# A change to a kernel

A Trainium2 kernel in raw Bass. Each change is traced through the code before it is run; then its result is given, and at the end why.

## The inputs

From the reference program:

~~~python
kernel_name = 'mk_seq_postln_d1_jaxref_r4_0ffbc5'
_drawn_inputs = setup_inputs
def setup_inputs(seed: int=0):
    np.random.seed(seed)
    _w = jnp.asarray
    def _L0_attn_setup():
        import math
        import jax, jax.numpy as jnp
        import numpy as np
        NUM_HEAD = 16
        EMB = 512
        HEAD_DIM = EMB // NUM_HEAD
        B, T = (2, 512)
        def get_slopes(n):
            start = 2 ** (-2 ** (-(math.log2(n) - 3)))
            return np.array([start * start ** i for i in range(n)], dtype=np.float32)
        key = jax.random.key(seed)
        ks = jax.random.split(key, 5)
        x = jax.random.normal(ks[0], (B, T, EMB), jnp.float32)
        def w(k, scale=0.02):
            return jax.random.normal(k, (EMB, EMB), jnp.float32) * scale
        return {'x': x, 'Wq': w(ks[1]), 'bq': jnp.zeros((EMB,), jnp.float32), 'Wk': w(ks[2]), 'bk': jnp.zeros((EMB,), jnp.float32), 'Wv': w(ks[3]), 'bv': jnp.zeros((EMB,), jnp.float32), 'Wo': w(ks[4], scale=0.02 / math.sqrt(24)), 'bo': jnp.zeros((EMB,), jnp.float32)}
    _L0_attn_in = _L0_attn_setup()
    def _L0_ffn_setup():
        import jax, jax.numpy as jnp
        import numpy as np
        D_MODEL = 512
        D_FF = 2048
        N_EXPERTS = 4
        B, S = (2, 512)
        key = jax.random.key(seed)
        ks = jax.random.split(key, 6)
        scale = 0.02
        return {'hidden_states': jax.random.normal(ks[0], (B, S, D_MODEL), dtype=jnp.float32), 'Wr': jax.random.normal(ks[1], (D_MODEL, N_EXPERTS), dtype=jnp.float32) * scale, 'br': jnp.zeros((N_EXPERTS,), dtype=jnp.float32), 'Wg': jax.random.normal(ks[2], (N_EXPERTS, D_MODEL, D_FF), dtype=jnp.float32) * scale, 'Wu': jax.random.normal(ks[3], (N_EXPERTS, D_MODEL, D_FF), dtype=jnp.float32) * scale, 'Wd': jax.random.normal(ks[4], (N_EXPERTS, D_FF, D_MODEL), dtype=jnp.float32) * scale}
    _L0_ffn_in = _L0_ffn_setup()
    _d = {'L0_attn_x': _L0_attn_in['x'], 'L0_attn_Wq': _L0_attn_in['Wq'], 'L0_attn_bq': _L0_attn_in['bq'], 'L0_attn_Wk': _L0_attn_in['Wk'], 'L0_attn_bk': _L0_attn_in['bk'], 'L0_attn_Wv': _L0_attn_in['Wv'], 'L0_attn_bv': _L0_attn_in['bv'], 'L0_attn_Wo': _L0_attn_in['Wo'], 'L0_attn_bo': _L0_attn_in['bo'], 'L0_ffn_Wr': _L0_ffn_in['Wr'], 'L0_ffn_br': _L0_ffn_in['br'], 'L0_ffn_Wg': _L0_ffn_in['Wg'], 'L0_ffn_Wu': _L0_ffn_in['Wu'], 'L0_ffn_Wd': _L0_ffn_in['Wd']}
    _x0 = _d['L0_attn_x']
    _d['L0_attn_x'] = jax.random.normal(jax.random.fold_in(jax.random.key(seed), 1), (4, 512, 512), dtype=_x0.dtype)
    del _x0
    return _d
def setup_inputs(seed=0):
    import zlib
    import numpy as np
    out = dict(_drawn_inputs(seed))
    spreads = {'L0_attn_bq': (0.0, 0.8),
     'L0_attn_bk': (0.0, 0.8),
     'L0_attn_bv': (0.0, 0.8),
     'L0_attn_bo': (0.0, 0.1),
     'L0_ffn_br': (0.0, 0.394)}
    factors = {'L0_attn_Wq': 8.0, 'L0_attn_Wk': 8.0, 'L0_attn_Wv': 4.601, 'L0_attn_Wo': 3.733}
    for name, (base, spread) in spreads.items():
        noise = np.random.default_rng([zlib.crc32(name.encode()), seed]).standard_normal(out[name].shape)
        drawn = base * np.exp(spread * noise) if base else spread * noise
        out[name] = jnp.asarray(drawn.astype(out[name].dtype))
    for name, factor in factors.items():
        out[name] = (out[name] * factor).astype(out[name].dtype)
    return out
~~~

## The kernel

This version passes the check below. Parts that the changes do not touch are left out, as marked.

~~~python
import math
from collections import deque
from contextlib import ExitStack
import numpy as np
import concourse.bass as bass
from concourse import mybir
F32 = mybir.dt.float32
F32R = mybir.dt.float32r
I32 = mybir.dt.int32
U32 = mybir.dt.uint32
ALU = mybir.AluOpType
ACT = mybir.ActivationFunctionType
AX_X = mybir.AxisListType.X
P = 128
NB, SEQ, D = 4, 512, 512
NH = 16
HD = D // NH
GH = P // HD
KT = D // P
QT = SEQ // P
NG = NB * (NH // GH)
GPB = NH // GH
NT = NB * QT
NE, FF = 4, 2048
NS = NT + NE - 1
NC = FF // P
ROW = D + 4
TRASH = 4095
EPS = 1e-5
MASKED = -1e30
C_FULL, C_SLOT, C_TOKEN, C_QSCALE = 0, NT, NT + NS, NT + NS + NT
N_SMALL = C_QSCALE + KT
class Signal:
    def __init__(self, ctx, nc, name):
        self.sem = ctx.enter_context(nc.semaphore(name))
        self.value = 0
class Lane:
    def __init__(self):
        self.steps = []
        self.waited = {}
    def wait(self, *tickets):
        for signal, value in tickets:
            if self.waited.get(signal, 0) < value:
                self.waited[signal] = value
                self.steps.append(lambda eng, s=signal.sem, v=value: eng.wait_ge(s, v))
    def run(self, make, signal=None, by=1):
        if signal is None:
            self.steps.append(make)
            return None
        self.steps.append(lambda eng: make(eng).then_inc(signal.sem, by))
        signal.value += by
        return (signal, signal.value)
    def emit(self, eng):
        for step in self.steps:
            step(eng)
class Map:
    def __init__(self, nc, at):
        self.nc, self.at = nc, (at + 31) // 32 * 32
    def put(self, name, shape, dtype):
        t = self.nc.alloc_sbuf_tensor_at(name, shape, dtype, offset=self.at)
        self.at += (4 * int(np.prod(shape[1:])) + 31) // 32 * 32
        return t
def slopes():
    start = 2 ** (-2 ** (-(math.log2(NH) - 3)))
    return [float(np.float32(start * start ** i)) for i in range(NH)]
def build(nc, x, Wq, bq, Wk, bk, Wv, bv, Wo, bo, Wr, br, Wg, Wu, Wd,
          c_ident, c_dist, c_before, c_small, c_qscale, out):
    SLOPE = slopes()
    xs_dram = nc.dram_tensor("xs_scratch", (NS * P, ROW), F32, kind="Internal").ap()
# ... lines 70 to 72 left out
    with ExitStack() as ctx:
        ctx.enter_context(nc.allow_non_contiguous_dma(reason="small vectors laid across partitions"))
        def signal(name):
            return Signal(ctx, nc, name)
        banks = [ctx.enter_context(nc.psum_tensor(f"bank{i}", [P, 512], F32)) for i in range(8)]
        pe, act, dve, pool, sp = (Lane() for _ in range(5))
        base = nc._sbuf_addr_for_side("left")
        keep = Map(nc, base)
        ident = keep.put("ident", [P, P], F32)
        small = keep.put("small", [P, N_SMALL], F32)
        logits = keep.put("logits", [P, NT, NE], F32)
# ... lines 84 to 90 left out
        mhalf = keep.put("mhalf", [P, 1], F32)
        x1_map = Map(nc, keep.at)
        x1 = x1_map.put("x1", [P, NT, ROW], F32)
        w_raw = Map(nc, keep.at).put("w_raw", [P, 4, KT, D], F32)
        p1 = Map(nc, x1_map.at)
        WK, WQ, WV, WO = range(4)
        w_hi = p1.put("w_hi", [P, 4, KT, D], F32R)
        w_lo = p1.put("w_lo", [P, 4, KT, D], F32R)
        dist = p1.put("dist", [P, SEQ], F32)
        x_tok = p1.put("x_tok", [P, 2, QT, D], F32)
        xT_hi = p1.put("xT_hi", [P, KT, SEQ], F32R)
        xT_lo = p1.put("xT_lo", [P, KT, SEQ], F32R)
        qk_hi = p1.put("qk_hi", [P, 2, 2, SEQ], F32R)
        qk_lo = p1.put("qk_lo", [P, 2, 2, SEQ], F32R)
        vT = p1.put("vT", [P, SEQ], F32)
        v = p1.put("v", [P, 2, QT, GH, 2 * HD], F32R)
        route = Map(nc, p1.at).put("route", [P, 12, NT, NE], F32)
        scores = p1.put("scores", [P, 2, SEQ], F32)
        probs = p1.put("probs", [P, 2, SEQ], F32)
        pT_hi = p1.put("pT_hi", [P, 2, SEQ], F32R)
        pT_lo = p1.put("pT_lo", [P, 2, SEQ], F32R)
        o_tok = p1.put("o_tok", [P, 2, QT, D], F32)
        oT_hi = p1.put("oT_hi", [P, KT, P], F32R)
        oT_lo = p1.put("oT_lo", [P, KT, P], F32R)
        res = p1.put("res", [P, D], F32)
        x1T = p1.put("x1T", [P, KT, P], F32)
        bo_row = p1.put("bo_row", [P, D], F32)
        pv_hi = p1.put("pv_hi", [P, 2, GH, HD], F32)
        pv_sum = p1.put("pv_sum", [P, 2, GH, HD], F32)
        bias_col = p1.put("bias_col", [P, 3, GPB], F32)
        wr = p1.put("wr", [P, KT, NE], F32)
        br_row = p1.put("br_row", [P, NE], F32)
        neg_max = p1.put("neg_max", [P, 4], F32)
        row_sum = p1.put("row_sum", [P, 2, GH], F32)
        row_inv = p1.put("row_inv", [P, 2, GH], F32)
        qscale = p1.put("qscale", [P, D], F32)
        before = p1.put("before", [P, P], F32)
        ones = p1.put("ones", [P, P], F32)
        filler_row = p1.put("filler_row", [P, ROW], F32)
        assert p1.at <= nc._sbuf_addr_for_side("right"), p1.at
        s_x = [signal(f"x_loaded{i}") for i in range(2)]
        s_w = [signal(f"w_loaded{i}") for i in range(4)]
        s_const, s_const2 = signal("constants_loaded"), signal("late_constants_loaded")
        s_fill = signal("scratch_prefilled")
        s_pool = signal("pool_setup")
        s_whi, s_wlo = signal("w_hi_done"), signal("w_lo_done")
        s_scores, s_biased, s_exp = signal("scores_done"), signal("biased_done"), signal("exp_done")
        s_pT, s_pThi, s_pTlo = signal("pT_done"), signal("pT_hi_done"), signal("pT_lo_done")
        s_pv, s_pvhi, s_pvsum, s_o = signal("pv_done"), signal("pv_hi_copied"), signal("pv_summed"), signal("o_done")
        s_inv = signal("row_inverse_done")
        s_side = signal("side_products_done")
        s_side_act, s_side_dve, s_side_pool = signal("side_act"), signal("side_dve"), signal("side_pool")
        s_route = signal("route_dve")
        T = {}
        def load(dst, src, sig, lane=sp):
            return lane.run(lambda e: e.dma_start(dst, src), sig, 16)
        def load_x(b):
            return load(x_tok[:, b % 2, :, :], x_rows[b], s_x[b % 2])
        T["x", 0] = load_x(0)
        for t, src in ((ident[:, :], c_ident), (small[:, :], c_small)):
            load(t, src, s_const)
        for n, vec in enumerate((bk, bq, bv)):
# ... lines 153 to 164 left out
        pool.run(lambda e: e.memset(ones[:, :], 1.0), s_pool)
        T["zero"] = pool.run(lambda e: e.memset(filler_row[:, :], 0.0), s_pool)
        pool.wait(T["zero"])
        T["fill"] = pool.run(lambda e: e.memset(filler_row[:, D + 1:D + 2], float(TRASH)), s_pool)
        pool.wait(T["const2"])
        T["bq"] = pool.run(lambda e: e.tensor_tensor(bias_col[:, 1, :], bias_col[:, 1, :],
# ... lines 171 to 176 left out
        for s in range(NS):
            T["scratch"] = load(xs_rows[:, s, :], filler_row[:, :], s_fill)
        def split_weight(n, hi_lane, lo_lane, need):
            hi_lane.wait(need)
            if hi_lane is act:
                T["whi", n] = act.run(lambda e: e.activation(w_hi[:, n, :, :], w_raw[:, n, :, :], ACT.Copy), s_whi)
            else:
                T["whi", n] = pool.run(lambda e: e.tensor_copy(w_hi[:, n, :, :], w_raw[:, n, :, :]), s_pool)
            lo_lane.wait(T["whi", n], need)
            sig = s_wlo if lo_lane is dve else s_pool
            T["wlo", n] = lo_lane.run(lambda e: e.tensor_tensor(
                w_lo[:, n, :, :], w_raw[:, n, :, :], w_hi[:, n, :, :].bitcast(F32), ALU.subtract), sig)
# ... lines 189 to 191 left out
        def flush():
            for job, bank, done in side["after"]:
                side["free"][bank] = job["read"](side_banks[bank], done)
                side["later"].extend(job.get("later", []))
            side["after"] = []
        def flush_later(n=None):
            while side["later"] and (n is None or n > 0):
                side["later"].popleft()()
                n = None if n is None else n - 1
        def ticket(*key):
            key = key if len(key) > 1 else key[0]
            if key not in T:
                flush()
            if key not in T:
                flush_later()
            return T[key]
        def side_work(budget):
            while budget > 0 and (side["left"] or queue):
                if not side["left"]:
                    job = queue.popleft()
                    bank = side["n"] % 2
                    side["n"] += 1
                    if any(b == bank for _, b, _ in side["after"]):
                        flush()
                    pe.wait(*side["free"][bank])
                    pe.wait(*[ticket(*k) for k in job["need"]])
                    side.update(job=job, bank=bank, left=list(job["matmuls"]))
                cost, make = side["left"].pop(0)
                bank = side["bank"]
                last = not side["left"]
                done = pe.run(lambda e, m=make, t=side_banks[bank]: m(e, t), s_side if last else None)
                budget -= cost
                if last:
                    T[side["job"]["name"]] = done
                    side["after"].append((side["job"], bank, done))
        def queued_cost():
            return sum(c for c, _ in side["left"]) + sum(c for j in queue for c, _ in j["matmuls"])
        def transposes(src):
            return [(53, lambda e, t, j=j: e.transpose(t[:, j * P:(j + 1) * P], src(j), ident[:, :]))
                    for j in range(4)]
        def hi_lo_products(st_hi, st_lo, mv_hi, mv_lo, ns):
            steps = [(a, b, k) for k in range(KT) for a, b in ((st_hi, mv_hi), (st_lo, mv_hi), (st_hi, mv_lo))]
            return [(ns, lambda e, t, a=a, b=b, k=k, n=n: e.matmul(t[:, :], a(k), b(k), start=(n == 0),
                                                                   stop=(n == len(steps) - 1)))
                    for n, (a, b, k) in enumerate(steps)]
        def split_read(hi, lo, key, hi_wait, lo_wait):
            def read(bank, done):
                act.wait(done, *hi_wait())
                T[key + ("hi",)] = a = act.run(lambda e: e.activation(hi, bank[:, :], ACT.Copy), s_side_act)
                dve.wait(a, *lo_wait())
                T[key + ("lo",)] = b = dve.run(lambda e: e.tensor_tensor(lo, bank[:, :], hi.bitcast(F32),
                                                                         ALU.subtract), s_side_dve)
                return [a, b]
            return read
        def xT_job(b, k):
            free = (lambda: [T["VT", b * GPB - 1]]) if b else (lambda: [])
            return {"name": ("xT", b, k), "need": [("x", b), ("const",)],
                    "matmuls": transposes(lambda j: x_tok[:, b % 2, j, k * P:(k + 1) * P]),
                    "read": split_read(xT_hi[:, k, :], xT_lo[:, k, :], ("xT", b, k), free, free)}
        def project_job(kind, g):
# ... lines 252 to 255 left out
            def read(bank, done):
                if kind == "VT":
                    act.wait(done, *([T["V", g - 1]] if g else []))
                    T["vT", g] = a = act.run(lambda e: e.activation(vT[:, :], bank[:, :], ACT.Identity, bias=bias),
                                             s_side_act)
# ... lines 261 to 274 left out
        def v_job(g):
            def read(bank, done):
                src = bank[:, :].rearrange("p (j h d) -> p j h d", j=QT, h=GH)
                hi, lo = v[:, g % 2, :, :, 0:HD], v[:, g % 2, :, :, HD:2 * HD]
                free = [T["pv_group", g - 2]] if g >= 2 else []
                act.wait(done, *free)
                a = act.run(lambda e: e.activation(hi, src, ACT.Copy), s_side_act)
                dve.wait(a, *free)
                T["v", g] = d = dve.run(lambda e: e.tensor_tensor(lo, src, hi.bitcast(F32), ALU.subtract), s_side_dve)
                return [a, d]
            return {"name": ("V", g), "need": [("vT", g)],
                    "matmuls": transposes(lambda j: vT[:, j * P:(j + 1) * P]), "read": read}
        def oT_job(t):
            b, i = divmod(t, QT)
            free = (lambda: [T["OP", t - 1]]) if t else (lambda: [])
            return {"name": ("OT", t), "need": [("o", b * GPB + m, i) for m in range(GPB)],
                    "matmuls": transposes(lambda k: o_tok[:, b % 2, i, k * P:(k + 1) * P]),
                    "read": split_read(oT_hi[:, :, :].rearrange("p k n -> p (k n)"),
                                       oT_lo[:, :, :].rearrange("p k n -> p (k n)"), ("OT", t), free, free)}
        def layer_norm(src, dst, slot, sig, free=()):
            def moments():
                dve.wait(T["ln_in", slot])
                a = dve.run(lambda e: e.bn_stats(stats[:, slot % 2, :], src), sig)
                dve.wait(a)
                a = dve.run(lambda e: e.bn_aggr(mv[:, slot % 2, :], stats[:, slot % 2, :]), sig)
                pool.wait(a)
                a = pool.run(lambda e: e.tensor_scalar(rstd[:, slot % 2, 0:1], mv[:, slot % 2, 1:2], EPS, None,
                                                       ALU.add), s_side_pool)
                pool.wait(a, T["mhalf"])
                T["rstd", slot] = pool.run(lambda e: e.tensor_tensor(rstd[:, slot % 2, 1:2], rstd[:, slot % 2, 0:1],
                                                                     mhalf[:, :], ALU.pow), s_side_pool)
            def normalise():
                dve.wait(T["rstd", slot], *free)
                T["ln", slot] = dve.run(lambda e: e.tensor_scalar(
                    dst, src, mv[:, slot % 2, 0:1], rstd[:, slot % 2, 1:2], ALU.subtract, ALU.mult), sig)
# ... lines 310 to 313 left out
            def read(bank, done):
                dve.wait(done, T["x+bo", b])
                T["ln_in", t] = T["res", t] = a = dve.run(lambda e: e.tensor_tensor(
                    res[:, :], bank[:, :], x_tok[:, b % 2, i, :], ALU.add), s_side_dve)
                return [a]
# ... lines 319 to 324 left out
        def x1T_job(t):
            def read(bank, done):
                act.wait(done, *([T["logit", t - 1]] if t else []))
                T["x1T", t] = a = act.run(lambda e: e.activation(x1T[:, :, :].rearrange("p k n -> p (k n)"),
                                                                 bank[:, :], ACT.Copy), s_side_act)
                return [a]
            return {"name": ("x1t", t), "need": [("ln", t)],
                    "matmuls": transposes(lambda k: x1[:, t, k * P:(k + 1) * P]), "read": read}
        def logit_job(t):
            def read(bank, done):
                dve.wait(done)
                T["logits", t] = a = dve.run(lambda e: e.tensor_tensor(logits[:, t, :], bank[:, 0:NE], br_row[:, :],
                                                                       ALU.add), s_side_dve)
                return [a]
            return {"name": ("logit", t), "need": [("x1T", t)],
                    "matmuls": [(107, lambda e, bank, k=k: e.matmul(bank[:, 0:NE], x1T[:, k, :], wr[:, k, :],
                                                                    start=(k == 0), stop=(k == KT - 1)))
                                for k in range(KT)], "read": read}
        units = [(g, i, h) for g in range(NG) for i in range(QT) for h in range(GH)]
        def unit_scores(u):
            g, i, h = units[u]
            rows, width = slice(h * HD, (h + 1) * HD), (i + 1) * P
            bank = banks[u % 2]
            pe.wait(ticket("Q", g, "lo"), ticket("K", g, "lo"))
            if u >= 2:
                pe.wait(T["biased", u - 2])
            q, k = slice(i * P, (i + 1) * P), slice(0, width)
            for n, (a, c) in enumerate(((qk_hi, qk_hi), (qk_lo, qk_hi), (qk_hi, qk_lo))):
                T["s", u] = pe.run(lambda e, n=n, a=a, c=c: e.matmul(
                    bank[:, 0:width], a[rows, g % 2, 1, q], c[rows, g % 2, 0, k], start=(n == 0), stop=(n == 2)),
                    s_scores if n == 2 else None)
            if i == QT - 1 and h == GH - 1:
                T["scores", g] = T["s", u]
            dve.wait(T["s", u], T["const2"])
            if u >= 2:
                dve.wait(T["exp", u - 2])
            T["biased", u] = dve.run(lambda e: e.tensor_tensor_reduce(
                out=scores[:, u % 2, 0:width], in0=bank[:, 0:width], in1=dist[:, SEQ - width:SEQ],
                scale=-SLOPE[(g % GPB) * GH + h], scalar=3e38, op0=ALU.add, op1=ALU.min,
                accum_out=neg_max[:, u % 4:u % 4 + 1]), s_biased)
            act.wait(T["biased", u])
            if u >= 2:
                act.wait(T["pT", u - 2])
            q2 = (g * QT + i) % 2
            if h == 0 and g * QT + i >= 2:
                act.wait(T["inv", g * QT + i - 2])
            T["exp", u] = act.run(lambda e: e.activation(
                probs[:, u % 2, 0:width], scores[:, u % 2, 0:width], ACT.Exp, scale=-1.0,
                bias=neg_max[:, u % 4:u % 4 + 1], accum_out=row_sum[:, q2, h:h + 1]), s_exp)
        def unit_transpose(u):
            g, i, h = units[u]
            width = (i + 1) * P
            bank = banks[2 + u % 2]
            pe.wait(T["exp", u])
            if u >= 2:
                pe.wait(T["pThi", u - 2], T["pTlo", u - 2])
            for j in range(i + 1):
                T["pT", u] = pe.run(lambda e, j=j: e.transpose(
                    bank[:, j * P:(j + 1) * P], probs[:, u % 2, j * P:(j + 1) * P], ident[:, :]),
                    s_pT if j == i else None)
            hi, lo = pT_hi[:, u % 2, 0:width], pT_lo[:, u % 2, 0:width]
            free = [T["pv", u - 2]] if u >= 2 else []
            act.wait(T["pT", u], *free)
            T["pThi", u] = act.run(lambda e: e.activation(hi, bank[:, 0:width], ACT.Copy), s_pThi)
            dve.wait(T["pThi", u], *free)
            T["pTlo", u] = dve.run(lambda e: e.tensor_tensor(lo, bank[:, 0:width], hi.bitcast(F32),
                                                             ALU.subtract), s_pTlo)
        def unit_values(u):
            g, i, h = units[u]
            qi = g * QT + i
            bank = banks[4 + qi % 2]
            pe.wait(T["pTlo", u], ticket("v", g))
            if h == 0 and qi >= 2:
                pe.wait(T["pvsum", qi - 2])
            for j in range(i + 1):
                blk = slice(j * P, (j + 1) * P)
                pe.run(lambda e, j=j, blk=blk: e.matmul(
                    bank[:, h * 2 * HD:(h + 1) * 2 * HD], pT_hi[:, u % 2, blk], v[:, g % 2, j, h, :],
                    start=(j == 0), stop=False))
                T["pv", u] = pe.run(lambda e, j=j, blk=blk: e.matmul(
                    bank[:, h * 2 * HD:h * 2 * HD + HD], pT_lo[:, u % 2, blk], v[:, g % 2, j, h, 0:HD],
                    start=False, stop=(j == i)), s_pv if j == i else None)
            if i == QT - 1 and h == GH - 1:
                T["pv_group", g] = T["pv", u]
            if h < GH - 1:
                return
            parts = bank[:, 0:2 * P].rearrange("p (h s d) -> p h s d", h=GH, s=2)
            act.wait(T["pv", u])
            if qi >= 2:
                act.wait(T["pvsum", qi - 2])
            T["pvhi", qi] = act.run(lambda e: e.activation(pv_hi[:, qi % 2, :, :], parts[:, :, 0, :], ACT.Copy), s_pvhi)
            dve.wait(T["exp", u])
            if qi >= 2:
                dve.wait(T["o", (qi - 2) // QT, (qi - 2) % QT])
            T["inv", qi] = dve.run(lambda e: e.reciprocal(row_inv[:, qi % 2, :], row_sum[:, qi % 2, :]), s_inv)
            dve.wait(T["pvhi", qi])
            T["pvsum", qi] = dve.run(lambda e: e.tensor_tensor(pv_sum[:, qi % 2, :, :], parts[:, :, 1, :],
                                                               pv_hi[:, qi % 2, :, :], ALU.add), s_pvsum)
            b, m = divmod(g, GPB)
            pool.wait(T["pvsum", qi], T["inv", qi])
            if b >= 2:
                pool.wait(ticket("OT", (b - 2) * QT + i))
            T["o", g, i] = pool.run(lambda e: e.tensor_tensor(
                o_tok[:, b % 2, i, m * P:(m + 1) * P].rearrange("p (h d) -> p h d", h=GH), pv_sum[:, qi % 2, :, :],
                row_inv[:, qi % 2, :].unsqueeze(2).to_broadcast([P, GH, HD]), ALU.mult), s_o)
        split_weight(WK, act, dve, T["w", WK])
        for k in range(KT):
            queue.append(xT_job(0, k))
        side_work(1e9)
        flush()
        queue.append(project_job("K", 0))
        T["wq_ready"] = T["wq"]
# ... lines 437 to 446 left out
        def add_bias_to_x(b):
            pool.wait(*[T["xT", b, k] for k in range(KT)])
            for j in range(QT):
                T["x+bo", b] = pool.run(lambda e, j=j: e.tensor_tensor(
                    x_tok[:, b % 2, j, :], x_tok[:, b % 2, j, :], bo_row[:, :], ALU.add), s_side_pool)
            if b + 1 < NB and b >= 1:
                pass
        add_bias_to_x(0)
        lazy = deque()
        for u in range(len(units) + 2):
            if u < len(units):
                g, i, h = units[u]
                step = i * GH + h
                if step == 0:
                    side_work(1e9 if queue else 0)
                    if g + 1 < NG:
                        for kind in ("K", "Q", "VT"):
                            queue.append(project_job(kind, g + 1))
                        queue.append(v_job(g + 1))
                        if (g + 2) % GPB == 0 and g + 2 < NG:
                            b = (g + 2) // GPB
                            for k in range(KT):
                                queue.append(xT_job(b, k))
                    if g % GPB == 0 and g:
                        b = g // GPB - 1
                        lazy.extend(range(b * QT, (b + 1) * QT))
                if lazy and step % 8 == 4:
                    t = lazy.popleft()
                    queue.extend((oT_job(t), o_project_job(t), x1T_job(t), logit_job(t)))
                unit_scores(u)
            if 1 <= u <= len(units):
                unit_transpose(u - 1)
            flush()
            flush_later(2)
            if u < len(units):
                side_work(queued_cost() / (GH * QT - step))
            if u >= 2:
                unit_values(u - 2)
            if u < len(units) and step == GH * QT - 1:
                if g % GPB == 2 and g // GPB + 1 < NB:
                    b = g // GPB + 1
                    side_work(1e9)
                    flush()
                    add_bias_to_x(b)
                if g % GPB == 1 and g // GPB >= 1 and g // GPB + 1 < NB:
                    b = g // GPB + 1
                    if b >= 2:
                        sp.wait(ticket("res", (b - 2) * QT + QT - 1))
                        T["x", b] = load_x(b)
        lazy.extend(range(NT - QT, NT))
        while lazy:
            t = lazy.popleft()
            queue.extend((oT_job(t), o_project_job(t), x1T_job(t), logit_job(t)))
        side_work(1e9)
        flush()
        flush_later()
        def rt(n):
            return route[:, n, :, :]
        def r_op(make, *waits):
            dve.wait(*waits)
            t = dve.run(make, s_route)
            dve.wait(t)
            return t
        EQ, DIFF, EXPD, HOT, FREE_, RANK, TOT, SCAN_A, SCAN_B, POS, TILES, TMP = range(12)
# ... lines 511 to 525 left out
        pe.wait(T["hot"])
        pe.run(lambda e: e.matmul(banks[0][:, 0:NT * NE], before[:, :], hot, start=True, stop=True))
        T["rank"] = pe.run(lambda e: e.matmul(banks[1][:, 0:NT * NE], ones[:, :], hot, start=True, stop=True), s_side)
        bank_te = [banks[n][:, 0:NT * NE].rearrange("p (t e) -> p t e", e=NE) for n in range(2)]
        r_op(lambda e: e.tensor_copy(rt(TOT), bank_te[1]), T["rank"])
        r_op(lambda e: e.tensor_copy(rt(SCAN_A), bank_te[1]))
# ... lines 532 to 553 left out
        r_op(lambda e: e.tensor_reduce(past_sum, past, AX_X, ALU.add))
        T["slot_expert"] = r_op(lambda e: e.tensor_scalar(slot_expert[:, :], past_sum, float(2 * P), None, ALU.mult))
        r_op(lambda e: e.tensor_tensor(rt(POS), rt(src), rt(TOT), ALU.subtract))
        r_op(lambda e: e.tensor_tensor(rt(POS), rt(POS), bank_te[0], ALU.add))
# ... lines 558 to 561 left out
        r_op(lambda e: e.tensor_reduce(route[:, TMP, :, 1], rt(EXPD), AX_X, ALU.add))
        r_op(lambda e: e.reciprocal(x1[:, :, D], route[:, TMP, :, 1]))
        T["rows_ready"] = r_op(lambda e: e.tensor_copy(x1[:, :, D + 1], small[:, C_TOKEN:C_TOKEN + NT]))
        r_op(lambda e: e.memset(x1[:, :, D + 2:D + 4], 0.0))
        s_scatter = signal("rows_scattered")
        pool.wait(T["position"], (s_route, s_route.value), T["scratch"])
        for t in range(NT):
            T["scattered"] = pool.run(lambda e, t=t: e.indirect_dma_start(
                out=xs_dram, out_offset=bass.IndirectOffsetOnAxis(ap=position[:, t:t + 1].bitcast(U32), axis=0),
                in_=x1[:, t, :], in_offset=None, bounds_check=NS * P - 1, oob_is_err=False), s_scatter, 16)
        p2 = Map(nc, x1_map.at)
        y = p2.put("y", [P, NS, D], F32)
        xsT_hi = p2.put("xsT_hi", [P, NS, KT, P], F32R)
        xsT_lo = p2.put("xsT_lo", [P, NS, KT, P], F32R)
        up_w = [[p2.put(f"up_{part}{k}", [P, NE, 2 * P], F32R) for k in range(KT)] for part in ("hi", "lo")]
        down_w = [p2.put(f"down_{part}", [P, NE, D], F32R) for part in ("hi", "lo")]
        NUPS = 2
        up_raw = p2.put("up_raw", [P, NUPS, KT, 2, P], F32)
        assert p2.at <= nc._sbuf_addr_for_side("right"), p2.at
        p3 = Map(nc, keep.at)
        hT_hi = p3.put("hT_hi", [P, NS, P], F32R)
        hT_lo = p3.put("hT_lo", [P, NS, P], F32R)
        silu = p3.put("silu", [P, 2, 2, P], F32)
        h_tok = p3.put("h_tok", [P, 2, 2, P], F32)
        NDS = 4
        down_raw = p3.put("down_raw", [P, NDS, D], F32)
        assert p3.at <= x1_map.at
        LN_BUFS = 4
        fin = Map(nc, up_raw_at := p2.at - 4 * NUPS * KT * 2 * P)
        out_rows_sb = [fin.put(f"out_row{n}", [P, D], F32) for n in range(LN_BUFS)]
        fin2 = Map(nc, p3.at - 4 * NDS * D)
        xs_back = [fin2.put(f"xs_back{n}", [P, D], F32) for n in range(NDS)]
        s_upraw = [signal(f"up_raw_loaded{n}") for n in range(NUPS)]
        s_downraw = [signal(f"down_raw_loaded{n}") for n in range(NDS)]
        s_rows = [signal(f"rows_loaded{n}") for n in range(5)]
        s_meta = signal("meta_loaded")
        s_token = signal("token_numbers")
        s_upw_hi, s_upw_lo = signal("up_hi"), signal("up_lo")
        s_dw_hi, s_dw_lo = signal("down_hi"), signal("down_lo")
        s_xsT, s_xsT_hi, s_xsT_lo = signal("xsT"), signal("xsT_hi_done"), signal("xsT_lo_done")
        s_up, s_silu, s_h, s_hT, s_hThi, s_hTlo = (signal(n) for n in (
            "up_products", "silu_done", "h_done", "hT_done", "hT_hi_done", "hT_lo_done"))
        s_down, s_y = signal("down_products"), signal("y_added")
        s_fin, s_rstd, s_back = signal("final_dve"), signal("final_pool"), [signal(f"xs_back{n}") for n in range(NDS)]
        s_out = [signal(f"out_written{n}") for n in range(LN_BUFS)]
        phase1_done = [T["mx"]]
        route_done = (s_route, s_route.value)
        def load_up(c, e):
            n = (c * NE + e) % NUPS
            sp.wait(*phase1_done, route_done)
            if c * NE + e >= NUPS:
                prev = c * NE + e - NUPS
                sp.wait(T["uphi", prev], T["uplo", prev])
            cols = slice(c * P, (c + 1) * P)
            for half, W in enumerate((Wg, Wu)):
                T["upraw", c * NE + e] = load(up_raw[:, n, :, half, :],
                                              W[e].rearrange("(k p) f -> p k f", p=P)[:, :, cols], s_upraw[n])
        def split_up(c, e):
            n = (c * NE + e) % NUPS
            idx = c * NE + e
            free = [T["up_chunk", c - 1]] if c else []
            for k in range(KT):
                src = up_raw[:, n, k, :, :].rearrange("p g f -> p (g f)")
                act.wait(T["upraw", idx], *free)
                T["uphi", idx] = act.run(lambda e_, k=k, src=src: e_.activation(up_w[0][k][:, e, :], src, ACT.Copy),
                                         s_upw_hi)
                lane, sig = dve, s_upw_lo
                lane.wait(T["uphi", idx], T["upraw", idx], *free)
                T["uplo", idx] = lane.run(lambda e_, k=k, src=src: e_.tensor_tensor(
                    up_w[1][k][:, e, :], src, up_w[0][k][:, e, :].bitcast(F32), ALU.subtract), sig)
        def load_down(c, e):
            idx = c * NE + e
            n = idx % NDS
            sp.wait(*phase1_done, T["scattered"])
            if idx >= NDS:
                sp.wait(T["dhi", idx - NDS], T["dlo", idx - NDS])
            T["draw", idx] = load(down_raw[:, n, :], Wd[e, c * P:(c + 1) * P, :], s_downraw[n])
        def split_down(c, e):
            idx = c * NE + e
            src = down_raw[:, idx % NDS, :]
            free = [T["down_chunk", c - 1]] if c else []
            act.wait(T["draw", idx], *free)
            T["dhi", idx] = act.run(lambda e_: e_.activation(down_w[0][:, e, :], src, ACT.Copy), s_dw_hi)
            dve.wait(T["dhi", idx], T["draw", idx], *free)
            T["dlo", idx] = dve.run(lambda e_: e_.tensor_tensor(down_w[1][:, e, :], src,
                                                                down_w[0][:, e, :].bitcast(F32), ALU.subtract), s_dw_lo)
        act.wait(*phase1_done, route_done)
# ... lines 649 to 653 left out
        for n, s0 in enumerate(range(0, NS, 4)):
            s1 = min(s0 + 4, NS)
            T["rows", n] = load(y[:, s0:s1, :], xs_rows[:, s0:s1, 0:D], s_rows[n])
        T["meta"] = load(meta[:, :, :], xs_rows[:, :, D:ROW], s_meta)
        for e in range(NE):
            split_up(0, e)
# ... lines 660 to 663 left out
        def split_rows(s):
            bank = banks[4 + s % 2]
            pe.wait(T["rows", s // 4])
            if s >= 2:
                pe.wait(T["xsTlo", s - 2])
            for k in range(KT):
                T["xsT", s] = pe.run(lambda e, k=k: e.transpose(bank[:, k * P:(k + 1) * P], y[:, s, k * P:(k + 1) * P],
                                                                ident[:, :]), s_xsT if k == KT - 1 else None)
            hi = xsT_hi[:, s, :, :].rearrange("p k n -> p (k n)")
            lo = xsT_lo[:, s, :, :].rearrange("p k n -> p (k n)")
            act.wait(T["xsT", s])
            T["xsThi", s] = act.run(lambda e: e.activation(hi, bank[:, :], ACT.Copy), s_xsT_hi)
            dve.wait(T["xsThi", s])
            T["xsTlo", s] = dve.run(lambda e: e.tensor_tensor(lo, bank[:, :], hi.bitcast(F32), ALU.subtract), s_xsT_lo)
        pairs = [tuple(s for s in (s0, s0 + 1) if s < NS) for s0 in range(0, NS, 2)]
        U_BANKS, T_BANKS, D_BANKS = (0, 1, 7), (2, 3), (4, 5, 6)
        count_u = {"pair": 0, "down": 0}
        registers, at = {}, {}
        def load_offset(eng, s):
            registers[s] = eng.alloc_register(f"slot{s}_expert")
            eng.load(registers[s], slot_expert[0:1, s:s + 1])
        def take_offset(eng, s, times):
            at[0] = eng.snap(registers[s], min_val=0, max_val=(NE - 1) * 2 * P) * times
        def up_pair(c, pr):
            idx = c * len(pairs) + pr
            slots = pairs[pr]
            bank = banks[U_BANKS[idx % 3]]
            if idx >= 3:
                pe.wait(T["h", idx - 3])
            for n, s in enumerate(slots):
                if c == 0:
                    split_rows(s)
                    pe.wait(T["xsTlo", s])
                    pe.run(lambda e, s=s: load_offset(e, s))
                pe.run(lambda e, s=s: take_offset(e, s, 1))
                seq = [(a, w, k) for k in range(KT) for a, w in ((xsT_hi, 0), (xsT_lo, 0), (xsT_hi, 1))]
                for q, (a, w, k) in enumerate(seq):
                    last = q == len(seq) - 1
                    T["up", idx] = pe.run(lambda e, s=s, n=n, q=q, a=a, w=w, k=k, last=last: e.matmul(
                        bank[:, n * 2 * P:(n + 1) * 2 * P], a[:, s, k, :],
                        up_w[w][k][:, :, :].rearrange("p a f -> p (a f)")[:, bass.ds(at[0], 2 * P)],
                        start=(q == 0), stop=last), s_up if last and n == len(slots) - 1 else None)
            m = len(slots)
            gu = bank[:, 0:m * 2 * P].rearrange("p (s g f) -> p s g f", s=m, g=2)
            act.wait(T["up", idx])
# ... lines 709 to 714 left out
            T["h", idx] = dve.run(lambda e: e.tensor_tensor(h_tok[:, idx % 2, 0:m, :], gu[:, :, 1, :],
                                                            silu[:, idx % 2, 0:m, :], ALU.mult), s_h)
        def transpose_pair(c, pr):
            idx = c * len(pairs) + pr
            slots = pairs[pr]
            m = len(slots)
            bank = banks[T_BANKS[idx % 2]]
            pe.wait(T["h", idx])
            if idx >= 2:
                pe.wait(T["hTlo", idx - 2])
            for n in range(m):
                T["hT", idx] = pe.run(lambda e, n=n: e.transpose(bank[:, n * P:(n + 1) * P], h_tok[:, idx % 2, n, :],
                                                                 ident[:, :]), s_hT if n == m - 1 else None)
            hi = hT_hi[:, slots[0]:slots[0] + m, :].rearrange("p s f -> p (s f)")
            lo = hT_lo[:, slots[0]:slots[0] + m, :].rearrange("p s f -> p (s f)")
            free = [T["down_chunk", c - 1]] if c else []
            act.wait(T["hT", idx], *free)
            T["hThi", idx] = act.run(lambda e: e.activation(hi, bank[:, 0:m * P], ACT.Copy), s_hThi)
            dve.wait(T["hThi", idx], *free)
            T["hTlo", idx] = dve.run(lambda e: e.tensor_tensor(lo, bank[:, 0:m * P], hi.bitcast(F32), ALU.subtract), s_hTlo)
        def down_slot(c, s):
            idx = c * NS + s
            bank = banks[D_BANKS[idx % 3]]
            pe.wait(T["hTlo", c * len(pairs) + s // 2])
            if idx >= 3:
                pe.wait(T["y", idx - 3])
            pe.run(lambda e: take_offset(e, s, D // (2 * P)))
            for q, (a, w) in enumerate(((hT_hi, 0), (hT_lo, 0), (hT_hi, 1))):
                T["down", idx] = pe.run(lambda e, q=q, a=a, w=w: e.matmul(
                    bank[:, :], a[:, s, :], down_w[w][:, :, :].rearrange("p a f -> p (a f)")[:, bass.ds(at[0], D)],
                    start=(q == 0), stop=(q == 2)), s_down if q == 2 else None)
            dve.wait(T["down", idx])
            if c == 0:
                T["y", idx] = dve.run(lambda e: e.tensor_copy(y[:, s, :], bank[:, :]), s_y)
            else:
                dve.wait(T["y", idx - NS])
                T["y", idx] = dve.run(lambda e: e.tensor_tensor(y[:, s, :], bank[:, :], y[:, s, :], ALU.add), s_y)
        def final_moments(s):
            nb = s % NDS
            sp.wait(*[T["dlo", NC * NE - 1]])
            if s >= NDS:
                sp.wait(T["res2", s - NDS])
            T["back", s] = load(xs_back[nb][:, :], xs_rows[:, s, 0:D], s_back[nb])
            dve.wait(T["back", s], T["y", (NC - 1) * NS + s], T["meta"])
            T["res2", s] = dve.run(lambda e: e.scalar_tensor_tensor(
                y[:, s, :], y[:, s, :], meta[:, s, 0:1], xs_back[nb][:, :], ALU.mult, ALU.add), s_fin)
# ... lines 761 to 767 left out
            pool.wait(a)
            a = pool.run(lambda e: e.tensor_scalar(rstd[:, s % 2, 0:1], mv[:, s % 2, 1:2], EPS, None, ALU.add), s_rstd)
            pool.wait(a)
            T["frstd", s] = pool.run(lambda e: e.tensor_tensor(rstd[:, s % 2, 1:2], rstd[:, s % 2, 0:1],
                                                               mhalf[:, :], ALU.pow), s_rstd)
        def final_store(s):
            n = s % LN_BUFS
            dve.wait(T["frstd", s], T["uplo", NC * NE - 1])
            if s >= LN_BUFS:
                dve.wait(T["stored", s - LN_BUFS])
            T["fln", s] = dve.run(lambda e: e.tensor_scalar(
                out_rows_sb[n][:, :], y[:, s, :], mv[:, s % 2, 0:1], rstd[:, s % 2, 1:2], ALU.subtract, ALU.mult), s_fin)
            pool.wait(T["fln", s], T["token"])
            T["stored", s] = pool.run(lambda e: e.indirect_dma_start(
                out=out_rows, out_offset=bass.IndirectOffsetOnAxis(ap=token[:, s:s + 1].bitcast(U32), axis=0),
                in_=out_rows_sb[n][:, :], in_offset=None, bounds_check=NT * P - 1, oob_is_err=False), s_out[n], 16)
        for c in range(NC):
            for pr in range(len(pairs) + 1):
                if pr < len(pairs):
                    up_pair(c, pr)
                if pr >= 1:
# ... lines 789 to 820 left out
_INS = ["x", "Wq", "bq", "Wk", "bk", "Wv", "bv", "Wo", "bo"]
_FFN = ["Wr", "br", "Wg", "Wu", "Wd"]
# ... lines 823 to 839 left out
def kernel(**inputs):
# ... lines 841 to 845 left out
    for name, a in named + list(constants().items()):
        a = np.ascontiguousarray(a)
        arrays[f"in_{name}_dram"] = a
        args.append(nc.dram_tensor(f"in_{name}_dram", a.shape, mybir.dt.from_np(a.dtype), kind="ExternalInput").ap())
    out = nc.dram_tensor("out_dram", (NB, SEQ, D), F32, kind="ExternalOutput").ap()
# ... lines 851 to 854 left out
~~~

## The check

Each version is built for the chip and then run in the instruction-level simulator with its race detector on. The run must end, and the outputs must be finite and agree with the reference within bounds. A version can fail by a data race, a semaphore race, a deadlock, NaN or inf, wrong values, a read of memory that it has not written, or a refusal by the build. The simulator fills memory that was never written with NaN and refuses most reads of bytes that still belong to an earlier tile.

## Change 1, to the kernel above

~~~diff
--- before.py
+++ after.py
@@ -28,6 +28,7 @@
 TRASH = 4095
 EPS = 1e-5
 MASKED = -1e30
+NRS = 4
 C_FULL, C_SLOT, C_TOKEN, C_QSCALE = 0, NT, NT + NS, NT + NS + NT
 N_SMALL = C_QSCALE + KT
 class Signal:
@@ -109,11 +110,13 @@
         probs = p1.put("probs", [P, 2, SEQ], F32)
         pT_hi = p1.put("pT_hi", [P, 2, SEQ], F32R)
         pT_lo = p1.put("pT_lo", [P, 2, SEQ], F32R)
+        filler_row = Map(nc, p1.at).put("filler_row", [P, ROW], F32)
         o_tok = p1.put("o_tok", [P, 2, QT, D], F32)
         oT_hi = p1.put("oT_hi", [P, KT, P], F32R)
         oT_lo = p1.put("oT_lo", [P, KT, P], F32R)
         res = p1.put("res", [P, D], F32)
         x1T = p1.put("x1T", [P, KT, P], F32)
+        pvT = p1.put("pvT", [2 * HD, GH * P], F32)
         bo_row = p1.put("bo_row", [P, D], F32)
         pv_hi = p1.put("pv_hi", [P, 2, GH, HD], F32)
         pv_sum = p1.put("pv_sum", [P, 2, GH, HD], F32)
@@ -121,12 +124,11 @@
         wr = p1.put("wr", [P, KT, NE], F32)
         br_row = p1.put("br_row", [P, NE], F32)
         neg_max = p1.put("neg_max", [P, 4], F32)
-        row_sum = p1.put("row_sum", [P, 2, GH], F32)
+        row_sum = p1.put("row_sum", [P, NRS, GH], F32)
         row_inv = p1.put("row_inv", [P, 2, GH], F32)
         qscale = p1.put("qscale", [P, D], F32)
         before = p1.put("before", [P, P], F32)
         ones = p1.put("ones", [P, P], F32)
-        filler_row = p1.put("filler_row", [P, ROW], F32)
         assert p1.at <= nc._sbuf_addr_for_side("right"), p1.at
         s_x = [signal(f"x_loaded{i}") for i in range(2)]
         s_w = [signal(f"w_loaded{i}") for i in range(4)]
@@ -137,6 +139,7 @@
         s_scores, s_biased, s_exp = signal("scores_done"), signal("biased_done"), signal("exp_done")
         s_pT, s_pThi, s_pTlo = signal("pT_done"), signal("pT_hi_done"), signal("pT_lo_done")
         s_pv, s_pvhi, s_pvsum, s_o = signal("pv_done"), signal("pv_hi_copied"), signal("pv_summed"), signal("o_done")
+        s_pvT, s_back_tr = signal("pvT_copied"), signal("values_transposed")
         s_inv = signal("row_inverse_done")
         s_side = signal("side_products_done")
         s_side_act, s_side_dve, s_side_pool = signal("side_act"), signal("side_dve"), signal("side_pool")
@@ -365,9 +368,10 @@
             act.wait(T["biased", u])
             if u >= 2:
                 act.wait(T["pT", u - 2])
-            q2 = (g * QT + i) % 2
-            if h == 0 and g * QT + i >= 2:
-                act.wait(T["inv", g * QT + i - 2])
+            qi = g * QT + i
+            q2 = qi % NRS
+            if h == 0 and qi >= NRS:
+                act.wait(T["inv", qi - NRS])
             T["exp", u] = act.run(lambda e: e.activation(
                 probs[:, u % 2, 0:width], scores[:, u % 2, 0:width], ACT.Exp, scale=-1.0,
                 bias=neg_max[:, u % 4:u % 4 + 1], accum_out=row_sum[:, q2, h:h + 1]), s_exp)
@@ -392,36 +396,49 @@
         def unit_values(u):
             g, i, h = units[u]
             qi = g * QT + i
-            bank = banks[4 + qi % 2]
+            bank = banks[4]
             pe.wait(T["pTlo", u], ticket("v", g))
-            if h == 0 and qi >= 2:
-                pe.wait(T["pvsum", qi - 2])
+            if h == 0 and qi >= 1:
+                pe.wait(T["pvT", qi - 1])
+            cols = slice(h * P, (h + 1) * P)
             for j in range(i + 1):
                 blk = slice(j * P, (j + 1) * P)
                 pe.run(lambda e, j=j, blk=blk: e.matmul(
-                    bank[:, h * 2 * HD:(h + 1) * 2 * HD], pT_hi[:, u % 2, blk], v[:, g % 2, j, h, :],
-                    start=(j == 0), stop=False))
+                    bank[0:2 * HD, cols], v[:, g % 2, j, h, :], pT_hi[:, u % 2, blk], start=(j == 0), stop=False))
                 T["pv", u] = pe.run(lambda e, j=j, blk=blk: e.matmul(
-                    bank[:, h * 2 * HD:h * 2 * HD + HD], pT_lo[:, u % 2, blk], v[:, g % 2, j, h, 0:HD],
-                    start=False, stop=(j == i)), s_pv if j == i else None)
+                    bank[0:2 * HD, cols], v[:, g % 2, j, h, :], pT_lo[:, u % 2, blk], start=False, stop=(j == i)),
+                    s_pv if j == i else None)
             if i == QT - 1 and h == GH - 1:
                 T["pv_group", g] = T["pv", u]
-            if h < GH - 1:
-                return
+            if h == GH - 1:
+                act.wait(T["pv", u])
+                if qi >= 1:
+                    act.wait(T["back", qi - 1])
+                T["pvT", qi] = act.run(lambda e: e.activation(pvT[:, :], bank[0:2 * HD, :], ACT.Copy), s_pvT)
+        def tile_values(qi):
+            g, i = divmod(qi, QT)
+            bank = banks[5]
+            pe.wait(T["pvT", qi])
+            if qi >= 1:
+                pe.wait(T["pvsum", qi - 1])
+            for h in range(GH):
+                T["back", qi] = pe.run(lambda e, h=h: e.transpose(
+                    bank[:, h * 2 * HD:(h + 1) * 2 * HD], pvT[:, h * P:(h + 1) * P], ident[0:2 * HD, 0:2 * HD]),
+                    s_back_tr if h == GH - 1 else None)
             parts = bank[:, 0:2 * P].rearrange("p (h s d) -> p h s d", h=GH, s=2)
-            act.wait(T["pv", u])
+            act.wait(T["back", qi])
             if qi >= 2:
                 act.wait(T["pvsum", qi - 2])
             T["pvhi", qi] = act.run(lambda e: e.activation(pv_hi[:, qi % 2, :, :], parts[:, :, 0, :], ACT.Copy), s_pvhi)
-            dve.wait(T["exp", u])
+            dve.wait(T["exp", qi * GH + GH - 1])
             if qi >= 2:
                 dve.wait(T["o", (qi - 2) // QT, (qi - 2) % QT])
-            T["inv", qi] = dve.run(lambda e: e.reciprocal(row_inv[:, qi % 2, :], row_sum[:, qi % 2, :]), s_inv)
+            T["inv", qi] = dve.run(lambda e: e.reciprocal(row_inv[:, qi % 2, :], row_sum[:, qi % NRS, :]), s_inv)
             dve.wait(T["pvhi", qi])
             T["pvsum", qi] = dve.run(lambda e: e.tensor_tensor(pv_sum[:, qi % 2, :, :], parts[:, :, 1, :],
                                                                pv_hi[:, qi % 2, :, :], ALU.add), s_pvsum)
             b, m = divmod(g, GPB)
-            pool.wait(T["pvsum", qi], T["inv", qi])
+            pool.wait(T["pvsum", qi], T["inv", qi], T["scratch"])
             if b >= 2:
                 pool.wait(ticket("OT", (b - 2) * QT + i))
             T["o", g, i] = pool.run(lambda e: e.tensor_tensor(
@@ -482,6 +499,8 @@
                 side_work(queued_cost() / (GH * QT - step))
             if u >= 2:
                 unit_values(u - 2)
+                if (u - 2) % GH == 1 and u - 2 >= GH:
+                    tile_values((u - 2) // GH - 1)
             if u < len(units) and step == GH * QT - 1:
                 if g % GPB == 2 and g // GPB + 1 < NB:
                     b = g // GPB + 1
@@ -493,6 +512,7 @@
                     if b >= 2:
                         sp.wait(ticket("res", (b - 2) * QT + QT - 1))
                         T["x", b] = load_x(b)
+        tile_values(len(units) // GH - 1)
         lazy.extend(range(NT - QT, NT))
         while lazy:
             t = lazy.popleft()
@@ -596,6 +616,7 @@
         s_rows = [signal(f"rows_loaded{n}") for n in range(5)]
         s_meta = signal("meta_loaded")
         s_token = signal("token_numbers")
+        s_upw_lo_pool = signal("up_lo_by_pool")
         s_upw_hi, s_upw_lo = signal("up_hi"), signal("up_lo")
         s_dw_hi, s_dw_lo = signal("down_hi"), signal("down_lo")
         s_xsT, s_xsT_hi, s_xsT_lo = signal("xsT"), signal("xsT_hi_done"), signal("xsT_lo_done")
@@ -625,7 +646,7 @@
                 act.wait(T["upraw", idx], *free)
                 T["uphi", idx] = act.run(lambda e_, k=k, src=src: e_.activation(up_w[0][k][:, e, :], src, ACT.Copy),
                                          s_upw_hi)
-                lane, sig = dve, s_upw_lo
+                lane, sig = (dve, s_upw_lo) if e == 0 else (pool, s_upw_lo_pool)
                 lane.wait(T["uphi", idx], T["upraw", idx], *free)
                 T["uplo", idx] = lane.run(lambda e_, k=k, src=src: e_.tensor_tensor(
                     up_w[1][k][:, e, :], src, up_w[0][k][:, e, :].bitcast(F32), ALU.subtract), sig)
@@ -690,6 +711,8 @@
             bank = banks[U_BANKS[idx % 3]]
             if idx >= 3:
                 pe.wait(T["h", idx - 3])
+            if pr == 0:
+                pe.wait(*[T[part, c * NE + e] for e in range(NE) for part in ("uphi", "uplo")])
             for n, s in enumerate(slots):
                 if c == 0:
                     split_rows(s)
@@ -738,6 +761,8 @@
             pe.wait(T["hTlo", c * len(pairs) + s // 2])
             if idx >= 3:
                 pe.wait(T["y", idx - 3])
+            if s == 0:
+                pe.wait(*[T[part, c * NE + e] for e in range(NE) for part in ("dhi", "dlo")])
             pe.run(lambda e: take_offset(e, s, D // (2 * P)))
             for q, (a, w) in enumerate(((hT_hi, 0), (hT_lo, 0), (hT_hi, 1))):
                 T["down", idx] = pe.run(lambda e, q=q, a=a, w=w: e.matmul(
~~~

### Trace

1. The hunks in order.
 - `NRS = 4` is added.
 - `filler_row` moves to `Map(nc, p1.at)`, which does not advance `p1`, so it lies under `o_tok`. `pvT` [64, 512] F32 is added.
 - `row_sum` goes from 2 slots to `NRS`. The old `filler_row` at the tail is dropped.
 - Signals `s_pvT` and `s_back_tr` are added.
 - The `row_sum` guard becomes `T["inv", qi - NRS]`.
 - `unit_values` uses bank 4 only, with v as stationary operand and pT as moving operand, and ACT copies the bank to `pvT`. The new `tile_values` transposes `pvT` into bank 5 and then does pvhi, inv, pvsum and o. Pool also waits `T["scratch"]`.
 - `tile_values` is called in the loop and once after it.
 - `s_upw_lo_pool` is added, and `split_up` puts the low part on Pool for e = 1..3.
 - `up_pair` and `down_slot` gain PE waits on all four experts' hi and lo parts.

2. Space: `filler_row` held 516*4 = 2064 bytes, padded to 2080. `pvT` takes 2048 and `row_sum` grows from 32 to 64. The change is -2080 + 2048 + 32 = 0, so `p1.at` ends where it did and the assert is unaffected.

3. Can `o_tok` be written while the prefill DMAs still read `filler_row`? The aliased bytes are `o_tok[:, 0, 0, :]` and 16 bytes of the next row. The only printed writer of `o_tok` is the Pool op giving `T["o", g, i]`, now behind `pool.wait(T["pvsum", qi], T["inv", qi], T["scratch"])`. `T["scratch"]` is the last of 19 loads on `s_fill`, value 19*16 = 304, the total of every increment on that signal, so it holds only when all 19 have landed. The memsets of `filler_row` come earlier on Pool, and the DMAs consume them. The lines between the memsets and the loop are left out, but the diff does not touch them.

4. Matmul shapes. `v[:, g % 2, j, h, :]` is [128 keys, 64] and `pT_hi[:, u % 2, blk]` is [128 keys, 128 queries], so the output is [64, 128], matching `bank[0:2 * HD, cols]` with cols h*128..h*128+127. Four heads fill 512 fp32, one bank. Rows 0-31 hold the product with v hi, rows 32-63 the product with v lo. The pT_lo matmul now covers both halves and adds the small lo*lo term, which is closer to the exact product.

5. Accumulation: does `start=(j == 0)` of head 1 destroy head 0? The Trainium skill's PSUM page says that the first-matmul flag clears bits over the bank and the written quadrants, not data. Head 0's group is finished before head 1's first matmul, because each call emits its matmuls together and PE completes matmuls in program order. With i = 3: j=0 hi overwrites, j=0 lo adds, and so on to j=3 lo, always on the same columns. No group resumes after another's start.

6. Bank 4 reuse. At qi = 1, h = 0 (unit 4), PE waits `T["pvT", 0]`, set in `unit_values(3)`. ACT reads the bank only after `act.wait(T["pv", u])` with u the last head, and earlier heads precede it on PE. PE and ACT never meet in bank 4.

7. `pvT` buffer and call times. `tile_values((u - 2) // GH - 1)` runs when (u-2)%4 == 1 and u-2 >= 4. First: u-2 = 5 gives tile 0. Middle: u-2 = 65 gives tile 15. Last in loop: u-2 = 253 gives tile 62. After the loop 256//4 - 1 = 63. Every tile runs exactly once, in order. For `pvT` at qi = 1, unit 7, ACT waits `T["back", 0]`, emitted after unit 5, so the key exists and the overwrite is ordered behind the transposes. PE waits `T["pvT", qi]`, emitted after unit 4qi+3, two units before.

8. Transpose: `pvT[:, h * P:(h + 1) * P]` is [64, 128], the identity slice is [64, 64], and the output [128, 64] lies at columns h*64. All are F32, starting at partition 0. Column h*64 + s*32 + d matches "p (h s d)"; s = 0 is the hi part and s = 1 the lo part, whose sum is the value product. Rows are queries, as `row_inv` expects.

9. Bank 5: PE waits `T["pvsum", qi - 1]`. That DVE op itself waited `T["pvhi", qi]` of its own tile, so both readers are finished, and they are serial with each other. `pv_hi` slot qi%2 waits pvsum(qi-2); `row_inv` and `pv_sum` wait o(qi-2). All two-slot buffers are guarded.

10. `row_sum` with four slots: at unit 4qi, ACT waits inv(qi-4). `tile_values(qi - 4)` was emitted at u = 4(qi-3)+3 = 4qi-9, before u = 4qi. For qi = 4: inv(0), emitted at u = 7, needed at u = 16. The reader takes `row_sum[:, qi % NRS, :]` after `T["exp", qi * GH + GH - 1]`, the last head's exp. Slots agree.

11. Is `T["o", ...]` late for `oT_job`? Batch 0's first job is queued at g = 4, step 4, u = 68. It needs o(3, 0), tile 12; even tile 15 is emitted at u = 67. The end-of-loop jobs follow `tile_values(63)`. `ticket("OT", (b - 2) * QT + i)` is asked later than before, so its key exists. No KeyError arises.

12. Deadlock: each printed wait takes a ticket already emitted, and every lane runs in emission order, so the new waits form no cycle. Pool's wait on the prefill depends only on SP loads issued early. Each new signal is incremented by one engine: ACT for `s_pvT`, PE for `s_back_tr`, Pool for `s_upw_lo_pool`.

13. Pool in `split_up`: operands are all in SBUF, and `split_weight` already has a lane choice with Pool doing the same subtract into F32R. Pool writes bytes that belonged to phase 1; it waits `T["uphi", idx]`, which ACT issues after `act.wait(*phase1_done, route_done)`, so the ordering carries over.

14. Could ACT's next chunk overwrite `up_w[0]` while Pool still reads it? ACT waits `T["up_chunk", c - 1]`. PE, before chunk c-1's matmuls, waits `T[part, c * NE + e]` for all e, including every `uplo`. So Pool's reads lie behind that ticket. The line that sets `up_chunk` is left out. It is taken only as the existing end-of-chunk ticket.

15. `up_raw` reuse: SP waits `T["uphi", prev], T["uplo", prev]` with prev = idx-2, whichever engine made it. The final output rows overlay all 8192 bytes of `up_raw`; DVE waits `T["uplo", 63]`, e = 3, Pool. That count covers idx 61 and 62 too, and idx 60 was DVE's own op, behind the PE and y chain. Closed.

16. The added waits need their keys when `up_pair(c, 0)` and `down_slot(c, 0)` are traced. Experts are chosen at run time, so all four parts must have been split before those matmuls in the passing version too; the main loop is left out, and `split_up(0, e)` is printed before it. The down waits only add order.

17. Phase change: bank 4's last ACT read is behind PE's own wait on `T["pvT", 63]`. Bank 5's last reads come before o(15, 3), which the last oT job needs on PE. Later PE writes to these banks are ordered.

18. Weighing: no fault was found. The riskiest access is the first write of `o_tok` over `filler_row`, closed by `T["scratch"]` in the Pool wait; next is Pool's read of `up_w[0]`, closed by the new PE wait at `pr == 0`. The remaining doubt is in lines left out. The version is expected to pass.

Verdict before the run: it passes the check (chance of passing: 88 in 100).

### Result

The version passed the check.

## Why change 1 passed

A near version failed with a data race:

~~~text
RaceCondition: Single-core race (core 0)
READ(up_lo0_103) without proper synchronization with prior op WRITE(up_lo0_103) which is Pool instruction #149, but this READ is only synchronized with Pool instructions through #148.
Prior Instruction I-1015 :  PL TensorTensor wait:S[up_raw_loaded0]>=64 out=[dt.float32r@up_lo0_103_set+512:[[1024, 128], [1, 256]]] in=[dt.float32@up_raw_109_set:[[2048, 128], [1, 256]], dt.float32@up_hi0_99_set+512:[[1024, 128], [1, 256]]] op=AluOpType.subtract  update:S[up_lo_by_pool]++1
[cut]
~~~

From that version to this one:

~~~diff
--- before.py
+++ after.py
@@ -712,4 +712,6 @@
             if idx >= 3:
                 pe.wait(T["h", idx - 3])
+            if pr == 0:
+                pe.wait(*[T[part, c * NE + e] for e in range(NE) for part in ("uphi", "uplo")])
             for n, s in enumerate(slots):
                 if c == 0:
@@ -760,4 +762,6 @@
             if idx >= 3:
                 pe.wait(T["y", idx - 3])
+            if s == 0:
+                pe.wait(*[T[part, c * NE + e] for e in range(NE) for part in ("dhi", "dlo")])
             pe.run(lambda e: take_offset(e, s, D // (2 * P)))
             for q, (a, w) in enumerate(((hT_hi, 0), (hT_lo, 0), (hT_hi, 1))):
~~~

It could most easily have broken at PE's first read of `up_w[1]`. `split_up` moves `uplo` for e = 1..3 to Pool, while `up_pair` takes its expert column at run time, so a matmul may read any expert's part. When DVE made every low part, PE's `pe.wait(T["xsTlo", s])` sat behind them on DVE's strict FIFO queue.

With Pool that chain stops short. Expert 1's last subtract frees `up_raw` slot 1; `sp.wait(T["uphi", prev], T["uplo", prev])` holds expert 3's load behind it; ACT's `uphi` for expert 3 precedes `xsThi`, and `xsTlo` follows. That covers Pool only through expert 1.

The near version's message agrees: the prior write is at `up_lo0_103_set+512`, with 256 elements per expert, hence expert 2, k = 0, from slot 0 after `up_raw_loaded0` reached 64 (four loads of 16). It is Pool #149; #148 is then expert 1, k = 3. The reader, likely a low-part matmul of `up_pair`, was synchronized only through #148.

In this version `pe.wait(*[T[part, c * NE + e] ...])` at `pr == 0` names every `uphi` and `uplo`. The rule, from the message and the code: a reader on another engine needs a wait that reaches the write, on the write itself or on work ordered behind it. The `down_slot` wait is not blamed by this run.

On a chip. No chip run of this version is shown, and a pass in the simulator leaves that open.

The trace in hindsight. The forecast was right. Step 14 decided it: it quotes the wait "`T[part, c * NE + e]` for all e, including every `uplo`". The trace uses it for ACT overwriting `up_w[0]`, not for PE reading `up_w[1]` after Pool's write, so the risk that the near version met is closed only in passing; step 16 leans on the passing version without naming the DVE order. Steps 3 and 12 lean on unseen lines around the prefill, step 14 on the unseen `up_chunk` line, step 16 on the unseen main loop. The pass settles these doubts for the simulator; whether the `down_slot` waits were needed is not run alone.

To carry over. When work that one engine did is split between two engines, check each reader that had been ordered only through the old engine's queue, and find a wait that reaches the last write of the new engine; a run-time index makes every part a possible read.
